# Query projection packed two heads per matmul, one ring bank per group instead of two, with the head order, copies and waits that follow

A Trainium2 kernel in raw Bass, reviewed for correctness before it was run.

## The reference

~~~python
import numpy as np
import jax
import jax.numpy as jnp
def _softmax(x, axis=-1):
    return jax.nn.softmax(x, axis=axis)
def _gelu(x):
    return jax.nn.gelu(x, approximate=True)
def _silu(x):
    return jax.nn.silu(x)
def _sigmoid(x):
    return jax.nn.sigmoid(x)
def _layernorm(x, axis=-1, eps=1e-05):
    m = jnp.mean(x, axis=axis, keepdims=True)
    v = jnp.var(x, axis=axis, keepdims=True)
    return (x - m) / jnp.sqrt(v + eps)
def _scatter_add(tgt, idx, src, axis=0):
    return tgt.at[idx].add(src)
def _segment_sum(src, seg, n):
    return jax.ops.segment_sum(src, seg, n)
kernel_name = 'mk_flamingo_gated_d1_seqx_r8_37eb9a'
def setup_inputs(seed: int=0):
    np.random.seed(seed)
    _w = jnp.asarray
    def _rec_inputs():
        import jax
        import jax.numpy as jnp
        _rk = jax.random.key(seed)
        x = -0.0002928 + 1 * jax.random.normal(jax.random.fold_in(_rk, 1), (8, 100, 128), jnp.float32)
        _lenS = 100 - jax.random.randint(jax.random.fold_in(_rk, 7), (8,), 0, max(1, 100 // 4) + 1, jnp.int32)
        _lenS2 = 1444 - jax.random.randint(jax.random.fold_in(_rk, 8), (8,), 0, max(1, 1444 // 4) + 1, jnp.int32)
        _ctx_512P = jax.random.normal(jax.random.fold_in(_rk, 11), (8, 16, 64), jnp.float32)
        _ctx_512c = jax.random.dirichlet(jax.random.fold_in(_rk, 511), 0.3 * jnp.ones((16,), jnp.float32), (8, 1444))
        _ctx_512t = jnp.einsum('bsk,bkd->bsd', _ctx_512c, _ctx_512P)
        _ctx_512t = _ctx_512t * jax.lax.rsqrt(jnp.mean(jnp.square(_ctx_512t)) + 1e-12) * 0.953939
        ctx_512 = -1.52775e-05 + 0.999936 * (_ctx_512t + 0.3 * jax.random.normal(jax.random.fold_in(_rk, 611), (8, 1444, 64), jnp.float32))
        _g = jax.random.normal(jax.random.fold_in(_rk, 9001), (2, 1), jnp.float32)
        _g = jnp.sign(_g) * jnp.maximum(jnp.abs(_g), 1.0) + (_g == 0) * 1.0
        g_xattn = _g[0]
        g_ffn = _g[1]
        return (x, ctx_512, g_xattn, g_ffn)
    x, ctx_512, g_xattn, g_ffn = _rec_inputs()
    def _L0_xattn_setup():
        import jax, jax.numpy as jnp
        import numpy as np
        NUM_HEADS = 16
        HEAD_DIM = 64
        Q_DIM = 128
        KV_DIM = 64
        INNER = NUM_HEADS * HEAD_DIM
        key = jax.random.key(seed)
        ks = jax.random.split(key, 7)
        B, N, M = (32, 128, 256)
        q = jax.random.normal(ks[0], (B, N, Q_DIM), dtype=jnp.float32)
        kv = jax.random.normal(ks[1], (B, M, KV_DIM), dtype=jnp.float32)
        Wq = jax.random.normal(ks[2], (Q_DIM, INNER), dtype=jnp.float32) / np.sqrt(Q_DIM)
        Wk = jax.random.normal(ks[3], (KV_DIM, INNER), dtype=jnp.float32) / np.sqrt(KV_DIM)
        Wv = jax.random.normal(ks[4], (KV_DIM, INNER), dtype=jnp.float32) / np.sqrt(KV_DIM)
        Wo = jax.random.normal(ks[5], (INNER, Q_DIM), dtype=jnp.float32) / np.sqrt(INNER)
        bo = jax.random.normal(ks[6], (Q_DIM,), dtype=jnp.float32) * 0.01
        return {'q': q, 'kv': kv, 'Wq': Wq, 'Wk': Wk, 'Wv': Wv, 'Wo': Wo, 'bo': bo}
    _L0_xattn_all = _L0_xattn_setup()
    _L0_xattn_in = {k: v for k, v in _L0_xattn_all.items() if k in ('Wq', 'Wk', 'Wv', 'Wo', 'bo')}
    del _L0_xattn_all
    def _L0_ffn_setup():
        import jax, jax.numpy as jnp
        import numpy as np
        BLOCK = 16
        _GRID = jnp.array([0.0, 0.5, 1.0, 1.5, 2.0, 3.0, 4.0, 6.0], dtype=jnp.float32)
        _MID = jnp.array([0.25, 0.75, 1.25, 1.75, 2.5, 3.5, 5.0], dtype=jnp.float32)
        def fp4_quant_dequant(x):
            shape = x.shape
            xb = x.reshape(shape[:-1] + (shape[-1] // BLOCK, BLOCK))
            scale = jnp.max(jnp.abs(xb), axis=-1, keepdims=True) / 6.0
            scale = jnp.maximum(scale, jnp.float32(1e-12))
            xn = xb / scale
            idx = jnp.searchsorted(_MID, jnp.abs(xn))
            q = _GRID[idx] * jnp.sign(xn) * scale
            return q.reshape(shape)
        def fp4_linear(x, w):
            xq = fp4_quant_dequant(x)
            wq = fp4_quant_dequant(w)
            return jnp.einsum('bsk,nk->bsn', xq, wq)
        key = jax.random.key(seed)
        k1, k2, k3, k4 = jax.random.split(key, 4)
        H, I = (128, 352)
        x = jax.random.normal(k1, (4, 512, H), dtype=jnp.float32)
        w_gate = jax.random.normal(k2, (I, H), dtype=jnp.float32) * 0.02
        w_up = jax.random.normal(k3, (I, H), dtype=jnp.float32) * 0.02
        w_down = jax.random.normal(k4, (H, I), dtype=jnp.float32) * 0.02
        return {'x': x, 'w_gate': w_gate, 'w_up': w_up, 'w_down': w_down}
    _L0_ffn_all = _L0_ffn_setup()
    _L0_ffn_in = {k: v for k, v in _L0_ffn_all.items() if k in ('w_gate', 'w_up', 'w_down')}
    del _L0_ffn_all
    return {'x': x, 'ctx_512': ctx_512, 'g_xattn': g_xattn, 'g_ffn': g_ffn, 'L0_xattn_Wq': _L0_xattn_in['Wq'], 'L0_xattn_Wk': _L0_xattn_in['Wk'], 'L0_xattn_Wv': _L0_xattn_in['Wv'], 'L0_xattn_Wo': _L0_xattn_in['Wo'], 'L0_xattn_bo': _L0_xattn_in['bo'], 'L0_ffn_w_gate': _L0_ffn_in['w_gate'], 'L0_ffn_w_up': _L0_ffn_in['w_up'], 'L0_ffn_w_down': _L0_ffn_in['w_down']}
def reference(x, ctx_512, g_xattn, g_ffn, L0_xattn_Wq, L0_xattn_Wk, L0_xattn_Wv, L0_xattn_Wo, L0_xattn_bo, L0_ffn_w_gate, L0_ffn_w_up, L0_ffn_w_down):
    import jax
    import jax.numpy as jnp
    def _L0_xattn_ref(q, kv, Wq, Wk, Wv, Wo, bo):
        import jax, jax.numpy as jnp
        import numpy as np
        NUM_HEADS = 16
        HEAD_DIM = 64
        Q_DIM = 128
        KV_DIM = 64
        INNER = NUM_HEADS * HEAD_DIM
        B, N, _ = q.shape
        M = kv.shape[1]
        scale = HEAD_DIM ** (-0.5)
        qh = (q @ Wq).reshape(B, N, NUM_HEADS, HEAD_DIM).transpose(0, 2, 1, 3)
        kh = (kv @ Wk).reshape(B, M, NUM_HEADS, HEAD_DIM).transpose(0, 2, 1, 3)
        vh = (kv @ Wv).reshape(B, M, NUM_HEADS, HEAD_DIM).transpose(0, 2, 1, 3)
        scores = jnp.einsum('bhnd,bhmd->bhnm', qh, kh) * scale
        attn = jax.nn.softmax(scores, axis=-1)
        out = jnp.einsum('bhnm,bhmd->bhnd', attn, vh)
        out = out.transpose(0, 2, 1, 3).reshape(B, N, INNER)
        return out @ Wo + bo
    def _L0_ffn_ref(x, w_gate, w_up, w_down):
        import jax, jax.numpy as jnp
        import numpy as np
        BLOCK = 16
        _GRID = jnp.array([0.0, 0.5, 1.0, 1.5, 2.0, 3.0, 4.0, 6.0], dtype=jnp.float32)
        _MID = jnp.array([0.25, 0.75, 1.25, 1.75, 2.5, 3.5, 5.0], dtype=jnp.float32)
        def fp4_quant_dequant(x):
            shape = x.shape
            xb = x.reshape(shape[:-1] + (shape[-1] // BLOCK, BLOCK))
            scale = jnp.max(jnp.abs(xb), axis=-1, keepdims=True) / 6.0
            scale = jnp.maximum(scale, jnp.float32(1e-12))
            xn = xb / scale
            idx = jnp.searchsorted(_MID, jnp.abs(xn))
            q = _GRID[idx] * jnp.sign(xn) * scale
            return q.reshape(shape)
        def fp4_linear(x, w):
            xq = fp4_quant_dequant(x)
            wq = fp4_quant_dequant(w)
            return jnp.einsum('bsk,nk->bsn', xq, wq)
        gate = fp4_linear(x, w_gate)
        y = fp4_linear(x, w_up)
        h = jax.nn.silu(gate) * y
        return fp4_linear(h, w_down)
    x = x + jnp.tanh(g_xattn[0]) * _L0_xattn_ref(_layernorm(x, axis=-1), ctx_512, L0_xattn_Wq, L0_xattn_Wk, L0_xattn_Wv, L0_xattn_Wo, L0_xattn_bo)
    x = x + jnp.tanh(g_ffn[0]) * _L0_ffn_ref(_layernorm(x, axis=-1), L0_ffn_w_gate, L0_ffn_w_up, L0_ffn_w_down)
    return x
_drawn_inputs = setup_inputs
def setup_inputs(seed=0):
    import zlib
    import numpy as np
    out = dict(_drawn_inputs(seed))
    spreads = {}
    factors = {'L0_xattn_bo': 7.507, 'L0_ffn_w_gate': 6.028, 'L0_ffn_w_up': 5.555, 'L0_ffn_w_down': 5.532}
    for name, (base, spread) in spreads.items():
        noise = np.random.default_rng([zlib.crc32(name.encode()), seed]).standard_normal(out[name].shape)
        drawn = base * np.exp(spread * noise) if base else spread * noise
        out[name] = jnp.asarray(drawn.astype(out[name].dtype))
    for name, factor in factors.items():
        out[name] = (out[name] * factor).astype(out[name].dtype)
    return out
~~~

## The kernel before

This version passed the check below.

Parts that the change does not touch are left out, as marked.

~~~python
from contextlib import ExitStack
import concourse.bass as bass
from concourse import mybir
F32 = mybir.dt.float32
F32R = mybir.dt.float32r
I32 = mybir.dt.int32
ALU = mybir.AluOpType
ACT = mybir.ActivationFunctionType
AX = mybir.AxisListType
B, N, D = 8, 100, 128
M, C = 1444, 64
H = 16
INNER = H * C
F = 352
BLOCK = 16
HG = H // 2
ROWS = HG * N
HALF = ROWS // 2
GROUPS = 2 * B
CHUNKS = 12
PFULL = M // CHUNKS
EXTRA = M - PFULL * CHUNKS
CROWS = [PFULL + (c < EXTRA) for c in range(CHUNKS)]
COFF = [sum(CROWS[:c]) for c in range(CHUNKS + 1)]
TILES, TROWS = 7, 116
TSIZE = [min(TROWS, ROWS - t * TROWS) for t in range(TILES)]
MAXC = [0, 482, 964, M]
PROBS = 6
SLOTS = 2 * CHUNKS
SCORE_BANKS, RING_BANKS = 2, 4
SUM_V = [0, 3, 9, 10, 11]
SUM_P = [1, 2, 4, 5, 6, 7, 8]
ADDS_V, ADDS_P = len(SUM_V), len(SUM_P) - 1
LAST_SUM_V, LAST_SUM_P = [0, 3, 6, 9, 10, 11], [1, 2, 4, 5, 7, 8]
assert all(CROWS[c] == CROWS[0] for c in SUM_V[:2] + SUM_P[:2] + LAST_SUM_V[:2] + LAST_SUM_P[:2])
EPS = 1e-5
EXPONENT = 0x7F800000
HALF_BIT = 0x00400000
FT = [128, 128, 96]
WALL = 3 * D + 3 * D + F
LINKS = 9
MAX_SLOTS = {1: 1, 2: 1, 4: 1, 5: 2, 7: 3, 8: 2, 10: 2, 11: 2, 12: 1, 13: 2, 14: 1, 15: 1, 16: 1, 17: 1}
FFN_SLOTS = {2: ('zT', 0), 4: ('gate', 0), 6: ('up', 0), 19: ('hT', 0), 20: ('hT', 1), 22: ('down', 0)}
W_SLOTS = {slot: ("wT", i) for i, slot in enumerate(FFN_SLOTS)}
POST_SLOTS = {6: ('sum', 0), 8: ('proj', 0), 10: ('proj', 1)}
CTX_SLOTS = {14: ('ctx', 0), 15: ('ctx', 1), 18: ('ctx', 2)}
XT_SLOT = 20
MAX_TILES_SLOT = 17
SHIFT_SLOT = 20
LN2_SLOTS = [12, 13, 17]
Z_SLOTS = [19, 19, 20, 21, 21, 21, 22, 22, 22]
SIGMOID_SLOTS = [5, 6]
H_SLOTS = [7, 8, 9, 10, 11, 12, 13, 14, 16]
ADD_LAG, LAST_ADD_SLOT = 3, 0
def ring_keys(g, slot):
    keys = []
    pre = g + 1 < GROUPS
    if pre and slot in (0, 1):
        keys += [("q", slot)]
    if g % 2 and slot in FFN_SLOTS:
        keys += [(FFN_SLOTS if g >= 3 else W_SLOTS)[slot]]
    if g % 2 == 0 and g + 2 < GROUPS and slot in CTX_SLOTS:
        keys += [CTX_SLOTS[slot]]
    if g >= 1 and slot in POST_SLOTS:
        keys += [POST_SLOTS[slot]]
    if g % 2 == 0 and g + 2 < GROUPS and slot == XT_SLOT:
        keys += [("xT", 0)]
    if pre and slot in MAX_SLOTS:
        done = sum(n for s, n in MAX_SLOTS.items() if s < slot)
        keys += [("max", u) for u in range(done, done + MAX_SLOTS[slot])]
    if pre and slot == SHIFT_SLOT:
        keys += [("shift", 0)]
    return keys
START = [("wkT", 0), ("wqT", 0), ("xT", 0), ("A", 0), ("ctx", 0), ("q", 0), ("ctx", 1)]
BETWEEN = {1: ('ctx', 2), 2: ('q', 1), 4: ('wqT', 1), 7: ('A', 1), 9: ('wvT', 0), 13: ('vo', 0), 14: ('vo', 1), 16: ('vo', 2), 20: ('vo', 3)}
for _u in range(3 * TILES):
    START += ([BETWEEN[_u]] if _u in BETWEEN else []) + [("max", _u)]
START += [("shift", 0)]
FINISH = [("proj", 0), ("proj", 1), ("sum", 0), ("zT", 0), ("gate", 0), ("up", 0), ("hT", 0), ("hT", 1), ("down", 0)]
def number_ring():
    index, n = {}, 0
    for key in START:
        index[(-1, key)] = n
        n += 1
    for g in range(GROUPS):
        for slot in range(SLOTS):
            for key in ring_keys(g, slot):
                index[(g, key)] = n
                n += 1
    for key in FINISH:
        index[(GROUPS, key)] = n
        n += 1
    return index
RING = number_ring()
RING_PER_LOOP = RING[(6, ("q", 0))] - RING[(2, ("q", 0))]
assert RING_PER_LOOP % RING_BANKS == 0
for _g in range(1, 10):
    for _s in range(SLOTS):
        for _k in ring_keys(_g, _s):
            if _k[0] != "wT":
                assert RING[(_g + 4, _k)] - RING[(_g, _k)] == RING_PER_LOOP
class Turn:
    def __init__(self, g, p=0):
        self.g, self.p = g, p
    def count(self, per_group, plus):
        return per_group * self.g + plus + (4 * per_group) * self.p
    def batch(self, ahead=0):
# ... lines 108 to 112 left out
    def ring(self, key):
        i = RING[(self.g, key)]
        assert self.g >= 1 or isinstance(self.p, int)
        return i % RING_BANKS, i // RING_BANKS + 1 + (RING_PER_LOOP // RING_BANKS) * self.p
    def before(self):
        return Turn(self.g - 1, self.p)
def xattn_ffn(nc, x, ctx_in, g_xattn, g_ffn, Wq, Wk, Wv, Wo, bo, w_gate, w_up, w_down, out):
    with ExitStack() as es:
        def sb(name, shape, dt=F32):
            return es.enter_context(nc.sbuf_tensor(name, shape, dt))
        def sem(name):
            return es.enter_context(nc.semaphore(name))
        scores = es.enter_context(nc.psum_tensor("scores", [128, SCORE_BANKS, 512], F32))
        attn = es.enter_context(nc.psum_tensor("attn", [128, 2, 512], F32))
        ring = es.enter_context(nc.psum_tensor("ring", [128, RING_BANKS, 512], F32))
        ident = sb("ident", [128, 128])
        ones = sb("ones", [128, 2])
        minus_half = sb("minus_half", [128, 1])
        eps = sb("eps", [128, 1])
        unused = sb("unused", [128, 2])
        shift_mask = sb("shift_mask", [128, TILES, TROWS])
        tanh_x = sb("tanh_x", [128, 1])
        tanh_f = sb("tanh_f", [128, 1])
        bo_bc = sb("bo_bc", [128, D])
        wq = sb("wq", [128, INNER])
        wk = sb("wk", [C, INNER])
        wv = sb("wv", [C, INNER])
        wo = sb("wo", [128, HG, D])
        wqT = sb("wqT", [128, HG, D])
        wkT = sb("wkT", [128, HG, 2, C])
        wvT = sb("wvT", [128, HG, 2, C])
        a_dup = sb("a_dup", [128, H, 2, C])
        vo = sb("vo", [128, H, D])
        w_raw = sb("w_raw", [128, WALL])
        w_fp4 = sb("w_fp4", [128, WALL])
        w_abs = sb("w_abs", [128, WALL])
        w_t = sb("w_t", [128, WALL])
        w_small = sb("w_small", [128, 2, WALL // BLOCK])
        gateT = sb("gateT", [128, F])
        upT = sb("upT", [128, F])
        downT = sb("downT", [128, 3, D])
        ctx_n = sb("ctx_n", [128, 2, CHUNKS, 2, C])
        k_hl = [sb(f"k_hl{i}", [128, M], F32R) for i in range(2)]
        k_h1 = [sb(f"k_h1{i}", [128, M], F32R) for i in range(2)]
        q_hh = sb("q_hh", [128, 2, ROWS], F32R)
        q_ls = sb("q_ls", [128, 2, TILES * TROWS], F32R)
        max3 = sb("max3", [128, TILES, 3])
        maxes = sb("maxes", [128, TILES])
        probs = sb("probs", [128, PROBS, ROWS])
        acc_v = sb("acc_v", [128, 2, ROWS])
        acc_p = sb("acc_p", [128, 2, ROWS])
        attn_sb = sb("attn_sb", [128, ROWS])
        rsum = sb("rsum", [128, HG])
        head_out = sb("head_out", [128, HG, D])
        x_in = sb("x_in", [128, 2, D])
        x_res = sb("x_res", [128, 2, D])
        x_hat = sb("x_hat", [128, D])
        xT = sb("xT", [128, 2, N])
        y = sb("y", [128, 2, D])
        stats = sb("stats", [128, 2, 8])
# ... lines 173 to 197 left out
        ring_free = [sem(f"ring_free{i}") for i in range(RING_BANKS)]
        q_hi_done = sem("q_hi_done")
        k_hi_done = sem("k_hi_done")
        ctx_copied = sem("ctx_copied")
# ... lines 202 to 238 left out
        def own_adds(t, which):
            own = len(chunks_of(t.g - 1)[which]) - 1
            return t.count((ADDS_V, ADDS_P)[which], own - (ADDS_V, ADDS_P)[which])
        def added(t, c, back=0):
            by_v, by_p = chunks_of(t.g - back)
            own, per, done = (by_v, ADDS_V, sum_v) if c in by_v else (by_p, ADDS_P, sum_p)
            return done, t.count(per, max(own.index(c), 1) - per * back)
        def all_groups(engine, group, finish):
            for g in (0, 1):
# ... lines 248 to 253 left out
            finish(Turn(GROUPS))
        def fp4(engine, link, src, dst, mag, step, small, rows, links, base):
            n = src.shape[1] // BLOCK
            blocks = lambda a: a.rearrange("p (n k) -> p n k", k=BLOCK)
            scale, inv = small[0:rows, 0, 0:n], small[0:rows, 1, 0:n]
            wide = lambda a: a.rearrange("p (n o) -> p n o", o=1).to_broadcast([rows, n, BLOCK])
            if link > 0:
                engine.wait_ge(links, base + link)
            if link == 0:
                op = engine.tensor_reduce(scale, blocks(src), AX.X, ALU.max, apply_absolute_value=True)
            elif link == 1:
                op = engine.tensor_scalar(scale, scale, 1.0 / 6.0, 1e-12, ALU.mult, ALU.max)
            elif link == 2:
                op = engine.reciprocal(inv, scale)
            elif link == 3:
                op = engine.tensor_tensor(blocks(mag), blocks(src), wide(inv), ALU.mult)
# ... lines 270 to 275 left out
            elif link == 7:
                op = engine.tensor_tensor(mag, mag, step, ALU.subtract)
            else:
                op = engine.tensor_tensor(blocks(dst), blocks(mag), wide(scale), ALU.mult)
            op.then_inc(links, 1)
        def weights_fp4(engine, link):
# ... lines 282 to 296 left out
        def _(sp):
# ... lines 298 to 322 left out
            def group(t):
                if t.g % 2 == 0 and t.g + 2 < GROUPS:
# ... lines 325 to 328 left out
                    if t.g >= 2:
                        sp.wait_ge(pv_done, t.count(12, 0))
                    load_ctx(t.batch(1), t.parity(1))
                if t.g % 2 and t.g >= 3:
# ... lines 333 to 339 left out
        def _(pool):
# ... lines 341 to 345 left out
            pool.affine_select(out=ident[:, :], in_=ident[:, :], compare_op=ALU.not_equal, fill=1.0, base=0,
                               pattern=[[-1, 128]], channel_multiplier=1).then_inc(consts_set, 1)
            def rstd_of(stat, which, stats_sem, count, eps_sem, rstd_sem, done):
                pool.wait_ge(stats_sem, count)
                pool.tensor_tensor(stat[0:N, 7:8], stat[0:N, 7:8], eps[0:N, :], ALU.add).then_inc(eps_sem, 1)
                pool.wait_ge(eps_sem, done)
                pool.tensor_tensor(rstd[0:N, which:which + 1], stat[0:N, 7:8], minus_half[0:N, :], ALU.pow).then_inc(rstd_sem, 1)
            def add_heads(t, step):
                if step == 0:
                    wait_reads(pool, (t, ("proj", 0)), (t, ("proj", 1)))
                else:
                    pool.wait_ge(head_done, t.count(4, step - 4))
                if step < 3:
                    n = 4 >> step
# ... lines 360 to 382 left out
            def add(t, c):
                own = chunks_of(t.g)[1]
                i, r = own.index(c), CROWS[c]
                pool.wait_ge(probs_full, t.count(SLOTS, 2 * c + 2))
                if i == 1:
                    if t.g >= 2:
                        pool.wait_ge(sum_v, t.count(ADDS_V, -ADDS_V))
                    left = probs[0:r, own[0], :]
                else:
                    pool.wait_ge(sum_p, t.count(ADDS_P, i - 1))
                    left = acc_p[0:r, t.g % 2, :]
                pool.tensor_tensor(acc_p[0:r, t.g % 2, :], left, probs[0:r, c % PROBS, :], ALU.add).then_inc(sum_p, 1)
# ... lines 395 to 409 left out
                        add(t, c)
            def finish(t):
                rstd_of(stats[:, 1, :], 1, ln2_stats, 2 * t.batch(), ln2_eps, ln2_rstd, t.batch())
            all_groups(pool, group, finish)
        @block.scalar
        def _(act):
            def ring_use(t, key):
                kind, k = key
                if kind not in ("wqT", "wkT", "wvT", "A", "vo", "wT", "q", "ctx", "xT", "zT", "proj", "gate", "up", "hT"):
                    return
                if key == ("wqT", 0) or kind == "proj" and t.g == GROUPS:
                    return
                bank, n = t.ring(key)
                src, free = ring[:, bank, :], ring_free[bank]
                act.wait_ge(ring_full[bank], n)
                if kind == "wqT" and k == 1:
                    act.activation(wqT[:, 4 * k:4 * k + 4, :], src, ACT.Copy).then_inc(free, 1)
                elif kind == "wkT":
                    for r in range(2):
                        rows = slice(r * C, (r + 1) * C)
                        op = act.activation(wkT[rows, :, r, :], src[rows, :].rearrange("p (j c) -> p j c", c=C), ACT.Copy)
                    op.then_inc(free, 1)
                elif kind == "wvT":
                    act.activation(wvT[:, :, 0, :], src, ACT.Copy)
                    act.activation(wvT[:, :, 1, :], src, ACT.Copy).then_inc(free, 1)
                elif kind == "A":
                    heads = src.rearrange("p (h c) -> p h c", c=C)
                    for i in range(2):
                        op = act.activation(a_dup[:, HG * k:HG * (k + 1), i, :], heads, ACT.Copy, scale=float(C) ** -0.5)
                    op.then_inc(free, 1)
                elif kind == "vo":
                    view = vo[:, :, :].rearrange("p (j r) n -> p r j n", r=2)
                    act.activation(view[:, k % 2, 4 * (k // 2):4 * (k // 2) + 4], src.rearrange("p (j n) -> p j n", n=D), ACT.Copy).then_inc(free, 1)
                elif kind == "wT":
                    if k == 0:
                        act.activation(gateT[:, :], src[:, 0:F], ACT.Copy).then_inc(free, 1)
                    elif k == 1:
                        act.activation(upT[:, 0:256], src[:, 0:256], ACT.Copy).then_inc(free, 1)
                    elif k == 5:
                        act.activation(upT[:, 256:F], src[:, 256:F], ACT.Copy).then_inc(free, 1)
                    else:
                        rows = FT[k - 2]
                        act.activation(downT[0:rows, k - 2, :], src[0:rows, 0:D], ACT.Copy).then_inc(free, 1)
                elif kind == "q":
                    half = (t.g + 1) % 2
                    act.activation(q_hh[:, half, k * HALF:(k + 1) * HALF], src[:, 0:HALF], ACT.Copy).then_inc(q_hi_done, 1)
                elif kind == "ctx":
                    a, b = COFF[4 * k], COFF[4 * k + 4]
                    par = t.parity(1)
                    if t.g >= 0:
                        act.activation(k_h1[par][0:C, a:b], src[0:C, 0:b - a], ACT.Copy)
                    act.activation(k_hl[par][:, a:b], src[:, 0:b - a], ACT.Copy).then_inc(k_hi_done, 1)
                elif kind == "xT":
                    par = 0 if t.g < 0 else t.parity(1)
                    act.activation(xT[:, par, :], src[:, 0:N], ACT.Copy).then_inc(free, 1)
                elif kind == "zT":
                    act.activation(zT[:, :], src[:, 0:N], ACT.Copy).then_inc(free, 1)
                elif kind == "proj":
                    if k == 0:
                        wait_reads(act, (t, ("sum", 0)))
                        if t.g >= 2:
                            act.wait_ge(head_done, t.count(4, -4))
                    for i in range(4):
                        h = 4 * k + i
                        op = act.activation(head_out[0:N, h, :], src[0:N, i * D:(i + 1) * D], ACT.Copy, scale=rsum[0:N, h:h + 1])
                    op.then_inc(free, 1)
                elif kind == "gate":
                    act.activation(e_gate[0:N, :], src[0:N, 0:F], ACT.Exp, scale=-1.0)
                    act.activation(gate[0:N, :], src[0:N, 0:F], ACT.Copy).then_inc(free, 1)
                elif kind == "up":
                    act.activation(up[0:N, :], src[0:N, 0:F], ACT.Copy).then_inc(free, 1)
                elif kind == "hT":
                    if k == 0:
                        act.activation(hT[:, 0:2, :], src[:, 0:2 * N], ACT.Copy).then_inc(free, 1)
                    else:
                        act.activation(hT[0:FT[2], 2, :], src[0:FT[2], 0:N], ACT.Copy).then_inc(free, 1)
            act.wait_ge(consts_v, 1)
            act.activation(unused[0:1, 1:2], unused[0:1, 1:2], ACT.Exp)
            act.wait_ge(consts_v, 2)
            for key in START:
                ring_use(Turn(-1), key)
                if key == ("q", 1):
                    act.wait_ge(small_in, 48)
                    act.activation(tanh_x[:, :], tanh_x[:, :], ACT.Tanh).then_inc(gates_set, 1)
                    act.activation(tanh_f[:, :], tanh_f[:, :], ACT.Tanh).then_inc(gates_set, 1)
                    act.wait_ge(k_hi_done, 3)
                    act.activation(k_h1[0][0:C, :], k_hl[0][0:C, :].bitcast(F32), ACT.Copy).then_inc(ctx_copied, 1)
            def copy_attn(t, k):
                act.wait_ge(pv_done, t.count(12, k - 1))
                act.activation(attn_sb[:, k * HALF:(k + 1) * HALF], attn[:, k, 0:HALF], ACT.Copy).then_inc(attn_copied, 1)
            def exps(t, slot):
                c, k = slot // 2, slot % 2
                r = CROWS[c]
                act.wait_ge(scores_full, t.count(SLOTS, slot + 1))
                old = c - PROBS
                if t.g > 0 or old >= 0:
                    back = old < 0
                    act.wait_ge(pv_done, t.count(12, old // 2 * 2 + k + 1))
                    if k == 0:
                        act.wait_ge(*added(t, old % CHUNKS, back))
                act.activation(probs[0:r, c % PROBS, k * HALF:(k + 1) * HALF], scores[0:r, slot % SCORE_BANKS, 0:HALF],
                               ACT.Exp).then_inc(probs_full, 1)
            def group(t):
                for slot in range(SLOTS):
                    exps(t, slot)
                    if t.g >= 1 and slot in (1, 3):
                        copy_attn(t, slot // 2)
                    for key in ring_keys(t.g, slot):
                        ring_use(t, key)
# ... lines 519 to 525 left out
        def _(pe):
            pe.wait_ge(consts_set, 5)
            def ring_use(t, key):
                kind, k = key
                bank, n = t.ring(key)
                if t.g > 0 or n > 1:
                    pe.wait_ge(ring_free[bank], n - 1)
                dst = ring[:, bank, :]
                if kind == "wqT":
                    pe.wait_ge(wq_in, 16)
                    for i in range(4):
                        mm = pe.transpose(dst[:, i * 128:(i + 1) * 128], wq[:, (4 * k + i) * 128:(4 * k + i + 1) * 128], ident[:, :])
                elif kind in ("wkT", "wvT"):
                    if kind == "wvT":
                        pe.wait_ge(wvo_in, 32)
                    else:
                        pe.wait_ge(wk_in, 16)
                    w = wk if kind == "wkT" else wv
                    for j in range(HG):
                        mm = pe.transpose(dst[:, j * C:(j + 1) * C], w[:, j * 128:(j + 1) * 128], ident[0:C, 0:C])
                elif kind == "A":
                    wait_reads(pe, (t, ("wqT", k)), (t, ("wkT", 0)), own=bank)
                    for i in range(4):
                        j = 4 * k + i
                        mm = pe.matmul(dst[:, i * 128:(i + 1) * 128], wqT[:, j, :], wkT[:, j, :, :].rearrange("p r c -> p (r c)"), start=True, stop=True)
                elif kind == "vo":
                    wait_reads(pe, (t, ("wvT", 0)), own=bank)
                    r = k % 2
                    for i in range(4):
                        j = 4 * (k // 2) + i
                        mm = pe.matmul(dst[:, i * D:(i + 1) * D], wvT[64 * r:64 * r + C, j, :, :].rearrange("p i c -> p (i c)"), wo[64 * r:64 * r + C, j, :], start=True, stop=True)
                elif kind == "wT":
                    pe.wait_ge(wq4, LINKS)
                    if k in (0, 1, 5):
                        first = 0 if k == 0 else 3
                        for i in {0: (0, 1, 2), 1: (0, 1), 5: (2,)}[k]:
                            mm = pe.transpose(dst[:, i * 128:i * 128 + FT[i]], w_fp4[0:FT[i], (first + i) * D:(first + i + 1) * D], ident[0:FT[i], 0:FT[i]])
                    else:
                        i = k - 2
                        mm = pe.transpose(dst[0:FT[i], 0:D], w_fp4[:, 6 * D + 128 * i:6 * D + 128 * i + FT[i]], ident[:, :])
                elif kind == "q":
                    if t.g % 2 and k == 0:
                        if t.g < 0:
                            wait_reads(pe, (t, ("xT", 0)), (t, ("A", 0)), own=bank)
                        else:
                            wait_reads(pe, (t.before(), ("xT", 0)), own=bank)
                    if t.g == 0 and k == 0:
                        wait_reads(pe, (t.before(), ("A", 1)), own=bank)
                    par = (t.g + 1) // 2 % 2
                    for i in range(4):
                        h = HG * ((t.g + 1) % 2) + 4 * k + i
                        mm = pe.matmul(dst[:, i * N:(i + 1) * N], a_dup[:, h, :, :].rearrange("p i c -> p (i c)"), xT[:, par, :], start=True, stop=True)
                elif kind == "ctx":
                    par = t.parity(1)
                    if k == 0:
                        pe.wait_ge(ctx_loaded[par], 64 * t.fills(1))
                    for c in range(4 * k, 4 * k + 4):
                        r, a = CROWS[c], COFF[c] - COFF[4 * k]
                        mm = pe.transpose(dst[:, a:a + r], ctx_n[0:r, par, c, :, :].rearrange("p i d -> p (i d)"), ident[0:r, 0:r])
                elif kind == "xT":
                    pe.wait_ge(ln1_done, 1 if t.g < 0 else t.batch(2))
                    mm = pe.transpose(dst[:, 0:N], x_hat[0:N, :], ident[0:N, 0:N])
                elif kind == "max":
                    tile, part = k // 3, k % 3
                    if k in (0, 9):
                        pe.wait_ge(q_hi_done, t.count(2, 3 + (k > 0)))
                    if t.g < 0 and k < 3:
                        wait_reads(pe, (t, ("ctx", k)), own=bank)
                    if t.g > 0 and t.g % 2 and k == 0:
                        wait_reads(pe, *[(t.before(), ("ctx", used)) for used in range(3)], own=bank)
                    par = (t.g + 1) // 2 % 2
                    rows, a, b = TSIZE[tile], MAXC[part], MAXC[part + 1]
                    mm = pe.matmul(dst[0:rows, 0:b - a], q_hh[:, (t.g + 1) % 2, tile * TROWS:tile * TROWS + rows], k_hl[par][:, a:b], start=True, stop=True)
                elif kind == "shift":
                    pe.wait_ge(max_done, t.count(1, 2))
                    mm = pe.matmul(dst[C:C + TILES, 0:TROWS], maxes[0:TROWS, :], ident[0:TROWS, 0:TROWS], start=True, stop=True)
                elif kind == "sum":
                    pe.wait_ge(sum_v, own_adds(t, 0) + 1)
                    for h in range(HG):
                        mm = pe.matmul(dst[0:N, h:h + 1], acc_v[0:CROWS[0], (t.g + 1) % 2, h * N:(h + 1) * N], ones[0:CROWS[0], 0:1], start=True, stop=True)
                elif kind == "proj":
                    pe.wait_ge(attn_copied, t.count(2, k - 1))
                    if k == 0 and t.g == 1:
                        wait_reads(pe, *[(Turn(-1), ("vo", part)) for part in range(4)], own=bank)
                    for i in range(4):
                        h = 4 * k + i
                        mm = pe.matmul(dst[0:N, i * D:(i + 1) * D], attn_sb[:, h * N:(h + 1) * N], vo[:, HG * ((t.g + 1) % 2) + h, :], start=True, stop=True)
                elif kind == "zT":
                    pe.wait_ge(zq4, LINKS * t.batch())
                    mm = pe.transpose(dst[:, 0:N], z_fp4[0:N, :], ident[0:N, 0:N])
                elif kind in ("gate", "up"):
                    wait_reads(pe, (t, ("zT", 0)), own=bank)
                    mm = pe.matmul(dst[0:N, 0:F], zT[:, :], (gateT if kind == "gate" else upT)[:, :], start=True, stop=True)
                elif kind == "hT":
                    pe.wait_ge(hq4, LINKS * t.batch())
                    for i in (0, 1) if k == 0 else (2,):
                        mm = pe.transpose(dst[0:FT[i], (i % 2) * N:(i % 2 + 1) * N], h_fp4[0:N, 128 * i:128 * i + FT[i]], ident[0:N, 0:N])
                elif kind == "down":
                    wait_reads(pe, (t, ("hT", 0)), (t, ("hT", 1)), own=bank)
                    for i in range(3):
                        mm = pe.matmul(dst[0:N, 0:D], hT[0:FT[i], i, :], downT[0:FT[i], i, :], start=(i == 0), stop=(i == 2))
                mm.then_inc(ring_full[bank], 1)
            for key in START:
                ring_use(Turn(-1), key)
            def score_slot(t, slot):
                c, k = slot // 2, slot % 2
                par, half, r, a = t.parity(), t.g % 2, CROWS[c], COFF[c]
                if t.g > 0 or slot >= SCORE_BANKS:
                    pe.wait_ge(probs_full, t.count(SLOTS, slot + 1 - SCORE_BANKS))
                if slot == 0:
                    wait_reads(pe, *[(t.before(), key) for key in (("q", 0), ("q", 1), ("shift", 0))])
                    if t.g == 0:
                        pe.wait_ge(ctx_copied, 1)
                        pe.wait_ge(consts_set, 9)
                cols = slice(k * HALF, (k + 1) * HALF)
                dst = scores[0:r, slot % SCORE_BANKS, 0:HALF]
                pe.matmul(dst, k_hl[par][:, a:a + r], q_hh[:, half, cols], start=True, stop=False)
                pe.matmul(dst, k_h1[par][0:C + TILES, a:a + r], q_ls[0:C + TILES, half, cols], start=False, stop=True).then_inc(scores_full, 1)
            def attn_pair(t, i, back):
                j, k = i // 2, i % 2
                par = (t.g - back) // 2 % 2
                pe.wait_ge(probs_full, t.count(SLOTS, 4 * j + 3 + k - SLOTS * back))
                if j == 0 and t.g >= 1:
                    pe.wait_ge(attn_copied, t.count(2, k - 1))
                for i in (1, 0):
                    c = 2 * j + i
                    r = CROWS[c]
                    mm = pe.matmul(attn[64 * i:64 * i + C, k, 0:HALF], ctx_n[0:r, par, c, 0, :], probs[0:r, c % PROBS, k * HALF:(k + 1) * HALF],
                                   start=(j == 0), stop=(j == CHUNKS // 2 - 1))
                mm.then_inc(pv_done, 1)
            def group(t):
                for slot in range(SLOTS):
                    score_slot(t, slot)
                    for key in ring_keys(t.g, slot):
                        ring_use(t, key)
                    if slot % 2 == 0:
                        i = slot // 2 - 2
                        if i >= 0:
# ... lines 664 to 673 left out
        def _(dve):
# ... lines 675 to 687 left out
            def last_heads(t):
# ... lines 689 to 705 left out
                wait_reads(dve, (t, ("proj", 0)), (t, ("proj", 1)))
                dve.tensor_tensor(y[0:N, par, :], y[0:N, par, :], head_out[0:N, 0, :], ALU.add).then_inc(head_done, 4)
            def sigmoid(t, half):
                if half == 0:
                    dve.wait_ge(hid_done, 3 * t.batch() - 2)
                cols = slice(half * F // 2, (half + 1) * F // 2)
                dve.reciprocal(e_gate[0:N, cols], e_gate[0:N, cols]).then_inc(sigmoid_done, 1)
            def ln_stats(step, src, stat, done, before):
                if step == 0:
                    dve.bn_stats(stat[0:N, 0:6], src).then_inc(done, 1)
                else:
                    dve.wait_ge(done, before + 1)
                    dve.memset(unused[0:1, 0:1], 0.0)
                    dve.bn_aggr(stat[0:N, 6:8], stat[0:N, 0:6]).then_inc(done, 1)
            def ln_apply(src, dst, stat, which, done):
                dve.tensor_scalar(dst, src, stat[0:N, 6:7], rstd[0:N, which:which + 1], ALU.subtract, ALU.mult).then_inc(done, 1)
            def ring_use(t, key):
                kind, k = key
                if kind not in ("q", "ctx", "max", "shift", "sum", "down") and key != ("wqT", 0):
                    return
                bank, n = t.ring(key)
                src, free = ring[:, bank, :], ring_free[bank]
                dve.wait_ge(ring_full[bank], n)
                if kind == "wqT":
                    dve.tensor_copy(wqT[:, 0:4, :], src.rearrange("p (j n) -> p j n", n=D)).then_inc(free, 1)
                elif kind == "q":
                    half = (t.g + 1) % 2
                    dve.wait_ge(q_hi_done, t.count(2, 2 + k + 1))
                    cols = slice(k * HALF, (k + 1) * HALF)
                    dve.tensor_tensor(q_ls[0:C, half, cols], src[0:C, 0:HALF], q_hh[0:C, half, cols].bitcast(F32), ALU.subtract).then_inc(free, 1)
                elif kind == "ctx":
                    par = t.parity(1)
                    dve.wait_ge(k_hi_done, 3 * t.batch(1) + k + 1)
                    a, b = COFF[4 * k], COFF[4 * k + 4]
                    dve.tensor_tensor(k_hl[par][C:128, a:b], src[C:128, 0:b - a], k_hl[par][C:128, a:b].bitcast(F32), ALU.subtract).then_inc(free, 1)
                elif kind == "max":
                    tile, part = k // 3, k % 3
                    rows = TSIZE[tile]
                    dve.tensor_reduce(max3[0:rows, tile, part:part + 1], src[0:rows, 0:MAXC[part + 1] - MAXC[part]], AX.X, ALU.max).then_inc(free, 1)
                elif kind == "shift":
                    dve.tensor_tensor(q_ls[C:C + TILES, (t.g + 1) % 2, :].rearrange("p (k n) -> p k n", k=TILES), shift_mask[C:C + TILES, :, :],
                                      src[C:C + TILES, 0:TROWS].rearrange("p (o n) -> p o n", o=1).to_broadcast([TILES, TILES, TROWS]), ALU.mult).then_inc(free, 1)
                elif kind == "sum":
                    dve.reciprocal(rsum[0:N, :], src[0:N, 0:HG]).then_inc(norm_done, 1)
                    dve.wait_ge(norm_done, t.count(1, 0))
                    dve.tensor_scalar(rsum[0:N, :], rsum[0:N, :], tanh_x[0:N, :], None, ALU.mult).then_inc(free, 1)
                elif kind == "down":
                    par = t.parity(-1)
                    dve.wait_ge(stored[par], 16 * t.fills(-1))
                    dve.scalar_tensor_tensor(out=y_out[0:N, par, :], in0=src[0:N, 0:D], scalar=tanh_f[0:N, :], in1=y[0:N, par, :],
                                             op0=ALU.mult, op1=ALU.add).then_inc(free, 1)
            def add(t, c):
                i, r = chunks_of(t.g)[0].index(c), CROWS[c]
                dve.wait_ge(probs_full, t.count(SLOTS, 2 * c + 2))
                if i == 1:
                    left = probs[0:r, SUM_V[0], :]
                else:
                    dve.wait_ge(sum_v, t.count(ADDS_V, i - 1))
                    left = acc_v[0:r, t.g % 2, :]
                dve.tensor_tensor(acc_v[0:r, t.g % 2, :], left, probs[0:r, c % PROBS, :], ALU.add).then_inc(sum_v, 1)
# ... lines 766 to 782 left out
            def ln2(t, step):
                b = t.batch(-1)
                par = t.parity(-1)
                if step < 2:
                    if step == 0:
                        dve.wait_ge(head_done, t.count(4, 0))
                    ln_stats(step, y[0:N, par, :], stats[:, 1, :], ln2_stats, 2 * b)
                else:
# ... lines 791 to 798 left out
            for key in START:
                if key[0] == "shift":
                    max_tiles(Turn(-1))
                    dve.wait_ge(consts_set, 7)
                ring_use(Turn(-1), key)
            dve.wait_ge(gates_set, 2)
            def group(t):
                even = t.g % 2 == 0
                for slot in range(SLOTS):
# ... lines 808 to 814 left out
                    if t.g >= 1 and slot == LAST_ADD_SLOT:
                        add(t.before(), CHUNKS - 1)
                    if t.g >= 1 and slot == LAST_ADD_SLOT + 1:
                        add_last(t)
# ... lines 819 to 855 left out
_INS = ["x", "ctx_512", "g_xattn", "g_ffn", "L0_xattn_Wq", "L0_xattn_Wk", "L0_xattn_Wv", "L0_xattn_Wo", "L0_xattn_bo",
        "L0_ffn_w_gate", "L0_ffn_w_up", "L0_ffn_w_down"]
def kernel(**inputs):
# ... lines 859 to 863 left out
    for name in _INS:
        a = np.ascontiguousarray(inputs[name])
        arrays[f"in_{name}"] = a
        args.append(nc.dram_tensor(f"in_{name}", a.shape, mybir.dt.from_np(a.dtype), kind="ExternalInput").ap())
    args.append(nc.dram_tensor("out", (B, N, D), F32, kind="ExternalOutput").ap())
# ... lines 869 to 872 left out
~~~

## The change

The projected queries of a group used to fill two ring banks, because each head was multiplied with a duplicated weight so that both partition halves held the same rows. This version multiplies two different heads at once, so one bank holds all eight heads: even heads on partitions 0–63 and odd heads on 64–127. ScalarE copies each half of the bank into both partition halves of `q_hh`, VectorE forms the low parts from the half that holds the head, and the output projection picks `vo` in the new even-then-odd order. This halves the projection matmuls and drops one ring turn per group.

~~~diff
--- before.py
+++ after.py
@@ -54,10 +54,10 @@
 ADD_LAG, LAST_ADD_SLOT = 3, 0
 def ring_keys(g, slot):
     keys = []
     pre = g + 1 < GROUPS
-    if pre and slot in (0, 1):
-        keys += [("q", slot)]
+    if pre and slot == 0:
+        keys += [("q", 0)]
     if g % 2 and slot in FFN_SLOTS:
         keys += [(FFN_SLOTS if g >= 3 else W_SLOTS)[slot]]
     if g % 2 == 0 and g + 2 < GROUPS and slot in CTX_SLOTS:
         keys += [CTX_SLOTS[slot]]
@@ -71,9 +71,9 @@
     if pre and slot == SHIFT_SLOT:
         keys += [("shift", 0)]
     return keys
 START = [("wkT", 0), ("wqT", 0), ("xT", 0), ("A", 0), ("ctx", 0), ("q", 0), ("ctx", 1)]
-BETWEEN = {1: ('ctx', 2), 2: ('q', 1), 4: ('wqT', 1), 7: ('A', 1), 9: ('wvT', 0), 13: ('vo', 0), 14: ('vo', 1), 16: ('vo', 2), 20: ('vo', 3)}
+BETWEEN = {1: ('ctx', 2), 4: ('wqT', 1), 7: ('A', 1), 9: ('wvT', 0), 13: ('vo', 0), 14: ('vo', 1), 16: ('vo', 2), 20: ('vo', 3)}
 for _u in range(3 * TILES):
     START += ([BETWEEN[_u]] if _u in BETWEEN else []) + [("max", _u)]
 START += [("shift", 0)]
 FINISH = [("proj", 0), ("proj", 1), ("sum", 0), ("zT", 0), ("gate", 0), ("up", 0), ("hT", 0), ("hT", 1), ("down", 0)]
@@ -140,9 +140,9 @@
         wo = sb("wo", [128, HG, D])
         wqT = sb("wqT", [128, HG, D])
         wkT = sb("wkT", [128, HG, 2, C])
         wvT = sb("wvT", [128, HG, 2, C])
-        a_dup = sb("a_dup", [128, H, 2, C])
+        a_all = sb("a_all", [128, H, C])
         vo = sb("vo", [128, H, D])
         w_raw = sb("w_raw", [128, WALL])
         w_fp4 = sb("w_fp4", [128, WALL])
         w_abs = sb("w_abs", [128, WALL])
@@ -433,11 +433,9 @@
                     act.activation(wvT[:, :, 0, :], src, ACT.Copy)
                     act.activation(wvT[:, :, 1, :], src, ACT.Copy).then_inc(free, 1)
                 elif kind == "A":
                     heads = src.rearrange("p (h c) -> p h c", c=C)
-                    for i in range(2):
-                        op = act.activation(a_dup[:, HG * k:HG * (k + 1), i, :], heads, ACT.Copy, scale=float(C) ** -0.5)
-                    op.then_inc(free, 1)
+                    act.activation(a_all[:, HG * k:HG * (k + 1), :], heads, ACT.Copy, scale=float(C) ** -0.5).then_inc(free, 1)
                 elif kind == "vo":
                     view = vo[:, :, :].rearrange("p (j r) n -> p r j n", r=2)
                     act.activation(view[:, k % 2, 4 * (k // 2):4 * (k // 2) + 4], src.rearrange("p (j n) -> p j n", n=D), ACT.Copy).then_inc(free, 1)
                 elif kind == "wT":
@@ -451,9 +449,12 @@
                         rows = FT[k - 2]
                         act.activation(downT[0:rows, k - 2, :], src[0:rows, 0:D], ACT.Copy).then_inc(free, 1)
                 elif kind == "q":
                     half = (t.g + 1) % 2
-                    act.activation(q_hh[:, half, k * HALF:(k + 1) * HALF], src[:, 0:HALF], ACT.Copy).then_inc(q_hi_done, 1)
+                    for r in range(2):
+                        cols, heads = slice(r * HALF, (r + 1) * HALF), src[64 * r:64 * r + C, 0:HALF]
+                        act.activation(q_hh[64 * r:64 * r + C, half, cols], heads, ACT.Copy).then_inc(q_hi_done, 1)
+                        act.activation(q_hh[64 - 64 * r:64 - 64 * r + C, half, cols], heads, ACT.Copy).then_inc(q_hi_done, 1)
                 elif kind == "ctx":
                     a, b = COFF[4 * k], COFF[4 * k + 4]
                     par = t.parity(1)
                     if t.g >= 0:
@@ -487,9 +488,9 @@
             act.activation(unused[0:1, 1:2], unused[0:1, 1:2], ACT.Exp)
             act.wait_ge(consts_v, 2)
             for key in START:
                 ring_use(Turn(-1), key)
-                if key == ("q", 1):
+                if key == ("ctx", 2):
                     act.wait_ge(small_in, 48)
                     act.activation(tanh_x[:, :], tanh_x[:, :], ACT.Tanh).then_inc(gates_set, 1)
                     act.activation(tanh_f[:, :], tanh_f[:, :], ACT.Tanh).then_inc(gates_set, 1)
                     act.wait_ge(k_hi_done, 3)
@@ -563,19 +564,19 @@
                     else:
                         i = k - 2
                         mm = pe.transpose(dst[0:FT[i], 0:D], w_fp4[:, 6 * D + 128 * i:6 * D + 128 * i + FT[i]], ident[:, :])
                 elif kind == "q":
-                    if t.g % 2 and k == 0:
+                    if t.g % 2:
                         if t.g < 0:
                             wait_reads(pe, (t, ("xT", 0)), (t, ("A", 0)), own=bank)
                         else:
                             wait_reads(pe, (t.before(), ("xT", 0)), own=bank)
-                    if t.g == 0 and k == 0:
+                    if t.g == 0:
                         wait_reads(pe, (t.before(), ("A", 1)), own=bank)
                     par = (t.g + 1) // 2 % 2
-                    for i in range(4):
-                        h = HG * ((t.g + 1) % 2) + 4 * k + i
-                        mm = pe.matmul(dst[:, i * N:(i + 1) * N], a_dup[:, h, :, :].rearrange("p i c -> p (i c)"), xT[:, par, :], start=True, stop=True)
+                    for i in range(HG // 2):
+                        h = HG * ((t.g + 1) % 2) + 2 * i
+                        mm = pe.matmul(dst[:, i * N:(i + 1) * N], a_all[:, h:h + 2, :].rearrange("p i c -> p (i c)"), xT[:, par, :], start=True, stop=True)
                 elif kind == "ctx":
                     par = t.parity(1)
                     if k == 0:
                         pe.wait_ge(ctx_loaded[par], 64 * t.fills(1))
@@ -587,9 +588,9 @@
                     mm = pe.transpose(dst[:, 0:N], x_hat[0:N, :], ident[0:N, 0:N])
                 elif kind == "max":
                     tile, part = k // 3, k % 3
                     if k in (0, 9):
-                        pe.wait_ge(q_hi_done, t.count(2, 3 + (k > 0)))
+                        pe.wait_ge(q_hi_done, t.count(4, 6 + 2 * (k > 0)))
                     if t.g < 0 and k < 3:
                         wait_reads(pe, (t, ("ctx", k)), own=bank)
                     if t.g > 0 and t.g % 2 and k == 0:
                         wait_reads(pe, *[(t.before(), ("ctx", used)) for used in range(3)], own=bank)
@@ -608,9 +609,9 @@
                     if k == 0 and t.g == 1:
                         wait_reads(pe, *[(Turn(-1), ("vo", part)) for part in range(4)], own=bank)
                     for i in range(4):
                         h = 4 * k + i
-                        mm = pe.matmul(dst[0:N, i * D:(i + 1) * D], attn_sb[:, h * N:(h + 1) * N], vo[:, HG * ((t.g + 1) % 2) + h, :], start=True, stop=True)
+                        mm = pe.matmul(dst[0:N, i * D:(i + 1) * D], attn_sb[:, h * N:(h + 1) * N], vo[:, HG * ((t.g + 1) % 2) + 2 * i + k, :], start=True, stop=True)
                 elif kind == "zT":
                     pe.wait_ge(zq4, LINKS * t.batch())
                     mm = pe.transpose(dst[:, 0:N], z_fp4[0:N, :], ident[0:N, 0:N])
                 elif kind in ("gate", "up"):
@@ -632,9 +633,9 @@
                 par, half, r, a = t.parity(), t.g % 2, CROWS[c], COFF[c]
                 if t.g > 0 or slot >= SCORE_BANKS:
                     pe.wait_ge(probs_full, t.count(SLOTS, slot + 1 - SCORE_BANKS))
                 if slot == 0:
-                    wait_reads(pe, *[(t.before(), key) for key in (("q", 0), ("q", 1), ("shift", 0))])
+                    wait_reads(pe, *[(t.before(), key) for key in (("q", 0), ("shift", 0))])
                     if t.g == 0:
                         pe.wait_ge(ctx_copied, 1)
                         pe.wait_ge(consts_set, 9)
                 cols = slice(k * HALF, (k + 1) * HALF)
@@ -729,11 +730,13 @@
                 if kind == "wqT":
                     dve.tensor_copy(wqT[:, 0:4, :], src.rearrange("p (j n) -> p j n", n=D)).then_inc(free, 1)
                 elif kind == "q":
                     half = (t.g + 1) % 2
-                    dve.wait_ge(q_hi_done, t.count(2, 2 + k + 1))
-                    cols = slice(k * HALF, (k + 1) * HALF)
-                    dve.tensor_tensor(q_ls[0:C, half, cols], src[0:C, 0:HALF], q_hh[0:C, half, cols].bitcast(F32), ALU.subtract).then_inc(free, 1)
+                    for r in range(2):
+                        rows, cols = slice(64 * r, 64 * r + C), slice(r * HALF, (r + 1) * HALF)
+                        dve.wait_ge(q_hi_done, t.count(4, 4 + 2 * r + 1))
+                        op = dve.tensor_tensor(q_ls[0:C, half, cols], src[rows, 0:HALF], q_hh[rows, half, cols].bitcast(F32), ALU.subtract)
+                    op.then_inc(free, 1)
                 elif kind == "ctx":
                     par = t.parity(1)
                     dve.wait_ge(k_hi_done, 3 * t.batch(1) + k + 1)
                     a, b = COFF[4 * k], COFF[4 * k + 4]
~~~

## The check

The check is the build for the chip, then a run in the instruction-level simulator with its race detector on. The run must end, and the outputs must be finite and agree with the reference within bounds. The ways it can end:

A. it passes
B. a data race: two accesses to the same memory (SBUF, PSUM or DRAM) that nothing orders, a PSUM bank conflict among them
C. a semaphore race: a wait that different increments can meet, or an increment or clear that is not ordered with a wait and can change what the wait sees
D. deadlock or hang: instructions wait on each other for ever, whether the build finds the cycle, the simulator stops, or the run times out
E. NaN or inf turns up in an output or on the way
F. wrong values: finite, but they differ from the reference by more than the check allows
G. a read of memory that was never written or still holds another tile's data, or an access out of bounds
H. the build refuses the kernel: no space, an operand or instruction that the hardware rules do not allow, or a check of the builder such as low-precision accumulation
I. the chip stops the program with an error

## The review, before the run

**Head order: safe.** The matmul on `a_all[:, h:h + 2, :]` with `h = HG*half + 2*i` puts head 2i on rows 0–63 and head 2i+1 on rows 64–127. Column position 4r+i of `q_hh` is therefore head 2i+r. `proj` reads position 4k+i with `vo[..., 2 * i + k, :]`, which matches. Sums, `rsum`, maxes and shifts all go by position.

**Ring numbering: safe.** An even group now has 30 keys and an odd group 32, so four groups have 124, a multiple of 4. Removing a key only moves each bank's previous use earlier, so no new wait cycle appears.

**`q_hi_done` counts: safe.** There are four increments per group, all from ScalarE.
- VectorE waits for 1 and 3 within the group. These are the copies that write the `q_hh` rows it reads.
- `max` 0 waits for 2. Tiles 0–2 end at column 348, below 400.
- `max` 9 waits for 4, which also covers the scores.

**`q_hh` and `q_ls` reuse: safe.** Both are rewritten only after `ring_full` of the new q. PE issues that q after the previous scores that read the same half.

**Startup: safe.** The tanh block moved to follow `("ctx", 2)`. Its `k_hi_done` wait for 3 is met by the copy just issued.

**Partition shifts: probably legal.** ScalarE reads rows 64–127 and writes 0–63, and the reverse. All starts are multiples of 32. The VectorE subtract has one PSUM and one SBUF input, both starting at the same partition.

**Bank release: safe, but only indirectly.** VectorE increments `ring_free` after waiting for copy 3, so the fourth copy may still be reading the bank.
- In a steady group the bank returns four keys later: `max` 3 at slot 5 when g is even, the FFN or `wT` key at slot 4 when g is odd.
- By then `score_slot` has waited on `probs_full` from `exps(1)` or later, which ScalarE issues after all four copies.
- At startup q is index 5 and the bank returns at index 9, `max` 1. That key waits for the `ctx` 1 read, and ScalarE's `ctx` 1 copy comes after the q copies.

**Least trusted: both engines reading the q bank.** Before, one ScalarE copy read the bank, and VectorE waited for it with `t.count(2, 2 + k + 1)`. No two engines were in the bank together.

Now ScalarE reads `heads` twice for each r, and VectorE waits only for the first read: `dve.wait_ge(q_hi_done, t.count(4, 4 + 2 * r + 1))`. With r = 0 and g = -1 the wait is for 1. VectorE then reads `src[0:64, 0:400]` while ScalarE's second copy reads the same bytes. With r = 1 the wait is for 3, and copy 4 overlaps the second subtract on partitions 64–127.

No semaphore orders either pair. ScalarE starts copy 2 straight after copy 1, and each operation streams 400 columns, so the overlap is practically certain in every group.

The Trainium skill's PSUM page says that two engines on one bank and 32-partition quadrant at once collide even when both only read, and that the readers mostly get wrong data. The `ctx` path avoids this by putting `k_hi_done` on the last ScalarE read. Here a wait for `4 + 2 * r + 2` would order each subtract after both copies of its half. The remaining overlap, subtract 0 with copies 3 and 4, would be on other quadrants.

The uncertainty is whether the race detector counts two reads of a PSUM bank as a conflict. If it looks only for pairs with a write, nothing else found here fails.

Chances: A 40, B 50, C 1, D 2, E 1, F 2, G 1, H 2, I 1.

Forecast: B

## The result

The version failed with a data race.

~~~text
PsumBankConflict: PSUM bank conflict (core 0): DVE READ(ring) and the earlier Activation READ(ring) both use PSUM bank 5, partitions 0-31, and nothing orders them: the earlier instruction is Activation instruction #8 and engine DVE is only synchronized with Activation instructions through #7. Two engines may not access one 2048-byte PSUM bank within the same 32-partition quadrant at the same time, reads included and whether or not their bytes overlap (here partitions 0-63 on Activation and 0-63 on DVE): the bank is one single-ported RAM per partition and the hardware does not arbitrate. On trn2 the NEFF runs to completion and NRT reports TRAINIUM_NC_ERROR_TYPE_PSUM_COLLISION (NRT_EXEC_COMPLETED_WITH_ERR, code 1004), a colliding read can return corrupted data and a colliding Activation or DVE write is mostly dropped; measured for every pairing of a PE write, an Activation read or write and a DVE read or write in one block, clean across quadrants and across banks. Order the two with a semaphore wait, or put them on different banks. (neuron-cc's scheduler fences such pairs, in a pass concourse does not run; Tile serializes the accesses to each PSUM bank.)
Prior Instruction I-656 : ACT Activation out=[dt.float32r@q_hh_set+102400:[[1600, 64], [1, 400]]] in=[dt.float32@ring_set+512:[[2048, 64], [1, 400]], 0, 1, 0] func=ActivationFunctionType.Copy  update:S[q_hi_done]++1
Current Instruction I-4135 : DVE TensorTensor wait:S[q_hi_done]>=1 out=[dt.float32r@q_ls_set:[[1624, 64], [1, 400]]] in=[dt.float32@ring_set+512:[[2048, 64], [1, 400]], dt.float32@q_hh_set:[[1600, 64], [1, 400]]] op=AluOpType.subtract 
~~~

## The repair

A later version passed the same check. Against the failing version:

~~~diff
--- before.py
+++ after.py
@@ -727,19 +727,19 @@
                 bank, n = t.ring(key)
                 src, free = ring[:, bank, :], ring_free[bank]
                 dve.wait_ge(ring_full[bank], n)
                 if kind == "wqT":
                     dve.tensor_copy(wqT[:, 0:4, :], src.rearrange("p (j n) -> p j n", n=D)).then_inc(free, 1)
                 elif kind == "q":
                     half = (t.g + 1) % 2
                     for r in range(2):
                         rows, cols = slice(64 * r, 64 * r + C), slice(r * HALF, (r + 1) * HALF)
-                        dve.wait_ge(q_hi_done, t.count(4, 4 + 2 * r + 1))
+                        dve.wait_ge(q_hi_done, t.count(4, 4 + 2 * r + 2))
                         op = dve.tensor_tensor(q_ls[0:C, half, cols], src[rows, 0:HALF], q_hh[rows, half, cols].bitcast(F32), ALU.subtract)
                     op.then_inc(free, 1)
                 elif kind == "ctx":
                     par = t.parity(1)
                     dve.wait_ge(k_hi_done, 3 * t.batch(1) + k + 1)
                     a, b = COFF[4 * k], COFF[4 * k + 4]
                     dve.tensor_tensor(k_hl[par][C:128, a:b], src[C:128, 0:b - a], k_hl[par][C:128, a:b].bitcast(F32), ALU.subtract).then_inc(free, 1)
                 elif kind == "max":
                     tile, part = k // 3, k % 3
~~~

## Why

**The lines.** For each half r, ScalarE now reads the same rows of the q bank twice, `src[64 * r:64 * r + C, 0:HALF]`. It increments `q_hi_done` after each copy, so half r is fully read only at 2r + 2 increments of the group. VectorE waits with `t.count(4, 4 + 2 * r + 1)`, one increment short. It then reads `src[rows, 0:HALF]` of the same bank on the same partitions.

**The trip.** The message's wait is `S[q_hi_done]>=1`. `t.count(4, 4 + 2 * r + 1)` gives 4g + 5 + 2r, which is 1 at g = -1, r = 0, the q of `START`. The other fields agree:
- The bank: `("q", 0)` is index 5 of `START`, so ring bank 5 % 4 = 1. That is the offset 512 in `ring_set+512`. Two banks for `scores` and two for `attn` come first in the code, which fits "PSUM bank 5".
- The earlier instruction: a `q_hh` row is 2 × 800 = 1600 elements, and 102400 / 1600 = 64. The destination starts at partition 64, so this is the second copy of r = 0, into `q_hh[64 - 64 * r:64 - 64 * r + C, half, cols]`.
- The numbers: counted from 1, ScalarE's work is the `Exp` on `unused`, two `wkT` copies, `xT`, `A`, `ctx` 0, then the two q copies of r = 0. The first q copy is #7 and the second #8. VectorE is "only synchronized with Activation instructions through #7".

**The order of events.** Copy #7 completes and raises `q_hi_done` to 1. ScalarE goes on to copy #8, which reads partitions 0–63 of the bank. VectorE's wait is already met, so its subtract reads the same partitions of that bank. No wait separates them. Both only read, but the checker applies the rule to reads too.

The same shortage exists at r = 1: the wait is for 3 while copy 4 reads partitions 64–127. It recurs in every later group, since the count advances by 4. The tool named only the first pair, so these follow from the arithmetic and were not reported.

**The repair.** It changes one line, to `t.count(4, 4 + 2 * r + 2)`. At g = -1 the waits become 2 and 4. Each subtract now starts after both ScalarE copies of its half. The increments sit on the copies themselves, so they mark completion and the order is real. This cures the conflict and does not merely silence the check.

Subtract 0 may still run beside copies 3 and 4. Those read partitions 64–127 of the bank while the subtract reads 0–63, so they use other quadrants. The passing run agrees that this is allowed.

The repair also makes the release of the bank direct: `op.then_inc(free, 1)` on the second subtract now comes after all four copies.

**What has nothing to do with it.** The two-head matmul, the `vo` index `2 * i + k`, the removed ring key, the moved tanh block and the `max` counts are unchanged in the version that passed.

**Not settled.** No run shows what the lost overlap costs in time. No chip run is shown.

## On a chip

By the Trainium skill's PSUM page it would do harm: a ScalarE read and a VectorE read of one bank and quadrant at the same time raised the collision error in every measured execute, with status 1004, and the readers mostly got wrong data. Here that can corrupt values going into `q_hh` or `q_ls`, provided the second copy and the subtract overlap in time, which the code allows. This rests on that page and the code; this kernel was not run on a chip.

## The review in hindsight

The review was right, and named the line and the pair that the tool reported. The deciding step was to count ScalarE's reads of the bank against the increments VectorE waits for: "VectorE waits only for the first read". It then applied the bank-and-quadrant rule to two reads instead of dismissing them as harmless. It also gave `4 + 2 * r + 2`, which is the repair, and explained why the overlap of subtract 0 with copies 3 and 4 may stay.

One point stayed open: "whether the race detector counts two reads of a PSUM bank as a conflict". That kept the chance of passing at 40. The message closes it with "reads included and whether or not their bytes overlap".

The heading "`q_hi_done` counts: safe" holds only for the data in `q_hh`, which is what its bullets argue. The rows VectorE reads there are indeed written by copies 1 and 3. The review treated the bank separately further down, so the heading did not mislead its forecast, but it reads oddly beside the fault.

## What to carry to other kernels

When one reader of a PSUM bank becomes several instructions, recount every wait on that bank by the last read in each quadrant, as well as by the instruction that produced the data the waiter needs. ScalarE and VectorE may not use the same bank and 32-partition quadrant at once, even when both only read. This rule does not forbid an overlap on different quadrants of the bank; the data passed between the engines still need their own waits.
